# A change to a kernel

A Trainium2 kernel in raw Bass. Each change is traced through the code before it is run; then its result is given, and at the end why.

## The inputs

The reference program's inputs, by name, type and shape:

~~~text
x: float32 [32, 128, 512]
ctx_512: float32 [32, 128, 128]
g_xattn: float32 [1]
g_ffn: float32 [1]
L0_ffn_Wg1: float32 [8, 512]
L0_ffn_Wg2: float32 [8, 8]
L0_ffn_Wup: float32 [8, 256, 512]
L0_ffn_bup: float32 [8, 256]
L0_ffn_Wdown: float32 [8, 512, 256]
L0_ffn_bdown: float32 [8, 512]
~~~

## The kernel

This version passes the check below. Parts that the changes do not touch are left out, as marked.

~~~python
import concourse.bass as bass
from concourse import mybir
from contextlib import ExitStack
F32 = mybir.dt.float32
F32R = mybir.dt.float32r
BF16 = mybir.dt.bfloat16
I32 = mybir.dt.int32
U32 = mybir.dt.uint32
ALU = mybir.AluOpType
ACT = mybir.ActivationFunctionType
X_AXIS = mybir.AxisListType.X
P = 128
B, S, D = 32, 128, 512
KV, G, HD = 8, 4, 16
H = KV * G
E, HE = 8, 256
DC, HC = D // P, HE // P
PAIRS = KV // 2
ROWS32 = 2 * HD
HALF = G * P
SEG = tuple(range(8, B + 1, 2))
# ... lines 22 to 31 left out
TILES = 2 * B + E - 1
EARLY = 2 * SEG[0] - (E - 1)
MIDDLE = 2 * SEG[KNOWN - 1]
PARTS = ((0, MIDDLE), (MIDDLE, TILES))
LATE = B - 4
WCHUNK = 512
WCOLS = E * (DC * HE + HC * D)
# ... lines 39 to 44 left out
O_LOAD, O_NORM, O_S, O_ST, O_OUT, O_GATE, O_ROUTE, O_SLOT = range(8)
# ... lines 46 to 50 left out
RING = 4
LOADS = 4
def valid(b, n=B):
    return not isinstance(b, int) or 0 <= b < n
def wait(eng, sem, value):
    if not isinstance(value, int) or value > 0:
        eng.wait_ge(sem, value)
# ... lines 58 to 75 left out
def block_kernel(nc, x_d, ctx_d, gx_d, gf_d, wg1_d, wg2_d, w_d, bup_d, bdn_d, out_d):
    slots_d = nc.dram_tensor("slots", (ROWS, D), F32, kind="Internal").ap()
# ... lines 78 to 80 left out
    with top:
        def sb(name, shape, dt, stack=top):
            return stack.enter_context(nc.sbuf_tensor(name, shape, dt))
        def sem(name):
            return top.enter_context(nc.semaphore(name))
        slot_all = sb("slot_all", [P, 2 * B], F32)
        gap_all = sb("gap_all", [P, B], F32)
        filled = sb("filled", [P, (B + 1) * E], F32)
        ends = sb("ends", [P, E], I32)
        tick = sb("tick", [P, 1], F32)
        tock = sb("tock", [P, 3], F32)
        ident_f = sb("ident_f", [P, P], F32)
# ... lines 93 to 97 left out
        w_hi = sb("w_hi", [P, WCOLS], F32R, p12)
        w_lo = sb("w_lo", [P, WCOLS], F32R, p12)
# ... lines 100 to 110 left out
        wst = sb("wst", [P, WCHUNK], F32, p1)
        x_in = [sb(f"x_in{i}", [P, D], F32, p1) for i in range(2)]
# ... lines 113 to 118 left out
        o_sb = sb("o_sb", [P, G * S], F32, p1)
# ... lines 120 to 127 left out
        before = sb("before", [P, P], BF16, p1)
        ones_b = sb("ones_b", [P, P], BF16, p1)
        spin = sb("spin", [P, D], BF16, p1)
        wg1 = sb("wg1", [P, DC * E], F32, p1)
        wg2 = sb("wg2", [E, E], F32, p1)
        st_n = sb("st_n", [P, 6], F32, p1)
        mv_n = sb("mv_n", [P, 2], F32, p1)
        ve_n = sb("ve_n", [P, 1], F32, p1)
        rs_n = sb("rs_n", [P, 1], F32, p1)
        st_o = sb("st_o", [P, 6], F32, p1)
        mv_o = sb("mv_o", [P, 2], F32, p1)
        ve_o = sb("ve_o", [P, 1], F32, p1)
        rs_o = sb("rs_o", [P, 1], F32, p1)
        minus_half = sb("minus_half", [P, 1], F32, p1)
        eps = sb("eps", [P, 1], F32, p1)
        rden = sb("rden", [P, G * 4], F32, p1)
        th_sb = sb("th_sb", [E, S], F32, p1)
        lg_sb = [sb(f"lg_sb{i}", [P, E], F32, p1) for i in range(2)]
# ... lines 146 to 150 left out
        m12 = [sb(f"m12_{i}", [P, E], BF16, p1) for i in range(2)]
        pos = sb("pos", [P, E], F32, p1)
        junk = sb("junk", [P, 3 * E], F32, p1)
        slot_f = sb("slot_f", [P, 2], F32, p1)
        x_res = [sb(f"x_res{i}", [P, D], F32, p1) for i in range(2)]
# ... lines 156 to 188 left out
        s_ps = top.enter_context(nc.psum_tensor("s_ps", [P, 2 * HALF], F32))
        st_ps = top.enter_context(nc.psum_tensor("st_ps", [P, 2 * HALF], F32))
        bank_q, bank_a, bank_b, bank_c = (top.enter_context(nc.psum_tensor(f"bank_{n}", [P, 512], F32)) for n in "qabc")
        bank = [s_ps[:, 0:512], s_ps[:, 512:1024], st_ps[:, 0:512], st_ps[:, 512:1024],
                bank_q[:, :], bank_a[:, :], bank_b[:, :], bank_c[:, :]]
# ... lines 194 to 196 left out
        x_loaded = [sem(f"x_loaded{i}") for i in range(2)]
        c_loaded = [sem(f"c_loaded{i}") for i in range(2)]
        res_loaded = [sem(f"res_loaded{i}") for i in range(2)]
        w_loaded = sem("w_loaded")
        w_hi_done, w_lo_done = sem("w_hi_done"), sem("w_lo_done")
        n_stats, n_mv, n_ve, n_rs, n_done = (sem(f"n_{n}") for n in ("stats", "mv", "ve", "rs", "done"))
        v_done, parity_done, pick_done = sem("v_done"), sem("parity_done"), sem("pick_done")
        qt_done, kt_done, qt_copied, kt_copied = sem("qt_done"), sem("kt_done"), sem("qt_copied"), sem("kt_copied")
# ... lines 205 to 208 left out
        pv_done, o_copied, on_done = sem("pv_done"), sem("o_copied"), sem("on_done")
        rden_done, att_done, res_done = (sem(n) for n in ("rden_done", "att_done", "res_done"))
        res_stored = [sem(f"res_stored{i}") for i in range(2)]
        o_stats, o_mv, o_ve, o_rs, z_done = (sem(n) for n in ("o_stats", "o_mv", "o_ve", "o_rs", "z_done"))
        zt_done, zt_copied, lg1_done, th_done, lg2_done, lg_copied = (
# ... lines 214 to 216 left out
        rank_done, pos_done, run_done, slot_done, sloti_done, slotall_done = (
# ... lines 218 to 238 left out
        def ring2(b, p, per=16):
            return (b - p) * (per // 2) + per
# ... lines 241 to 338 left out
        def _(pool):
# ... lines 340 to 372 left out
            last = g.memset(v_aug[0][:, :].rearrange("p (k c) -> p k c", c=32)[:, :, HD:HD + 1], 1.0)
            for i in range(1, RING):
                last = g.memset(v_aug[i][:, :].rearrange("p (k c) -> p k c", c=32)[:, :, HD:HD + 1], 1.0)
# ... lines 376 to 502 left out
            def rows_of(lo, hi):
                first, last = (SEG[lo - 1] if lo else 0), SEG[hi - 1]
                nj, each = hi - lo, 2 * (last - first) // (hi - lo)
                cols = slice(2 * first, 2 * last)
# ... lines 507 to 510 left out
                then(g.tensor_tensor(
                    c, slot_all[:, cols].rearrange("p (j n) -> p j n", j=nj).unsqueeze(3).to_broadcast(
                        [P, nj, each, PAIR]), per_level(from_slot), ALU.subtract))
                then(g.tensor_scalar(c, c, 0.0, None, ALU.is_ge))
                then(g.tensor_tensor(c, c, per_level(back_by), ALU.mult))
                add_up(c, PAIR, 1)
                then(g.tensor_tensor(shift[:, cols].rearrange("p (j n) -> p j n", j=nj),
                                     slot_all[:, cols].rearrange("p (j n) -> p j n", j=nj), c[:, :, :, 0],
                                     ALU.subtract))
# ... lines 520 to 533 stand in the diff
                    g.tensor_tensor(x_res[p5_][:, :], x_res[p5_][:, :], z[q5][:, :], ALU.add).then_inc(res_done, 1)
                    if TAB0 <= s < TAB0 + 11:
                        if s == TAB0:
                            pool.wait_ge(run_done, SEG[KNOWN - 1])
                        table(0, s - TAB0)
                    pool.wait_ge(o_mv, b5 + 1)
# ... lines 540 to 545 stand in the diff
                    for j in range(2):
# ... lines 547 to 558 stand in the diff
                    g.memset(r_in[0][:, :], 0.0).then_inc(zero_done, 1)
            pipeline(step, STEPS, RING)
            pool.wait_ge(run_done, B)
# ... lines 562 to 565 left out
            for b in range(B - 2, B):
                pool.wait_ge(res_stored[b % 2], ring2(b, b % 2))
# ... lines 568 to 571 left out
            def stored_through(n):
                for p in range(2):
                    pool.wait_ge(y_stored[p], ring2(n - 1 - (n - 1 - p) % 2, p))
            def gather(m, n):
                for j, (y, done, read) in enumerate(((y2, y2_loaded, mix1), (y1, y1_loaded, mix2))):
                    if m - YRING < LATE:
                        wait(pool, read, m - YRING + 1)
# ... lines 579 to 585 left out
            for s in range(TSTEPS):
                for m in mixed_at(s - 2):
# ... lines 588 to 591 left out
                    g.tensor_tensor(r_in[m % RRING][:, :], r_in[m % RRING][:, :], y1[m % YRING][:, :],
                                    ALU.add).then_inc(mix2, 1)
# ... lines 594 to 600 left out
        def _(act):
# ... lines 602 to 605 left out
            act.dma_start(wg2[:, :], wg2_d).then_inc(const_dma, 16)
# ... lines 607 to 610 left out
            def gate_tanh(b):
                act.wait_ge(lg1_done, b + 1)
                wait(act, lg2_done, b)
                a.activation(th_sb[:, :], bank_c[0:E, 0:S], ACT.Tanh).then_inc(th_done, 1)
            def gate_rows(b):
                act.wait_ge(zt_done, b + 1)
                wait(act, lg1_done, b)
                a.activation(z_t[:, :], bank_c[:, :], ACT.Copy).then_inc(zt_copied, 1)
            def step(s, u):
# ... lines 620 to 626 stand in the diff
                    if i == 0:
                        wait(act, pv_done, 2 * b + half - 1)
                    out = probs[:, :].rearrange("t (h k j n) -> t h k j n", h=2, k=2, j=2)[:, half, :, i, :]
                    a.activation(out, st_ps[:, :].rearrange("t (k n) -> t k n", k=2), ACT.Exp,
                                 scale=HD ** -0.5).then_inc(exp_done[half], 1)
                def o_out(b, grp):
                    act.wait_ge(pv_done, 2 * b + grp + 1)
                    wait(act, on_done, 2 * b + grp)
# ... lines 635 to 655 stand in the diff
                    act.wait_ge(kt_done, b1 + 1)
                    wait(act, st_done[1], 2 * (b1 - 4) + 2)
                    for i in range(2):
                        a.activation(k_t[r1][:, i * P:(i + 1) * P], bank_c[:, 0:P], ACT.Copy,
# ... lines 660 to 674 stand in the diff
                act.wait_ge(ht_done, t + 1)
                wait(act, dn_done, t - 1)
                a.activation(hh[p][:, :], bank[4 + p][:, 0:HE], ACT.Copy).then_inc(hh_done, 1)
            def tile_rows(t):
                p = t % 2
                act.wait_ge(ft_done, t + 1)
                wait(act, up_done, t - 1)
                a.activation(zh[p][:, :], bank[p][:, :], ACT.Copy).then_inc(zh_done, 1)
# ... lines 683 to 694 left out
            def tile_tanh(t):
                p = t % 2
                act.wait_ge(u_done, t + 1)
                wait(act, ht_done, t - 1)
                a.activation(t_sb[p][:, :], u_sb[p][:, :], ACT.Tanh, scale=0.5).then_inc(tanh_done, 1)
            def tile_step(s):
# ... lines 701 to 706 left out
                for m in mixed_at(s):
                    if m >= LATE:
                        continue
                    if m == 0:
                        act.wait_ge(coef_step, 4)
# ... lines 712 to 717 stand in the diff
            act.wait_ge(pv_done, 2 * B)
            act.wait_ge(tab_in[0], 32)
            tile_rows(0)
            tile_rows(1)
            gate_rows(B - 1)
# ... lines 723 to 726 left out
            gate_tanh(B - 1)
# ... lines 728 to 733 left out
        def _(dve):
# ... lines 735 to 737 left out
            v.tensor_reduce(parity[:, 1:2], tooth[:, :], X_AXIS, ALU.add).then_inc(parity_done, 1)
            dve.wait_ge(parity_done, 3)
            v.tensor_scalar(parity[:, 0:1], parity[:, 1:2], -1.0, 1.0, ALU.mult, ALU.add).then_inc(parity_done, 1)
# ... lines 741 to 743 left out
            def weights_sum(b, grp):
                o = bank_b[:, :].rearrange("p (g k c) -> p g k c", g=G, c=32)
                dve.wait_ge(on_done, 2 * b + grp + 1)
                v.reciprocal(rden[:, :].rearrange("p (g k) -> p g k", g=G), o[:, :, :, HD]).then_inc(rden_done, 1)
            def attend(b, q, grp):
                o = bank_b[:, :].rearrange("p (g k c) -> p g k c", g=G, c=32)
                dve.wait_ge(rden_done, 2 * b + grp + 1)
                if grp == 0:
                    wait(dve, scattered[q], ring4(b - RING, q, 32))
                v.tensor_tensor(
                    z[q][:, :].rearrange("p (k g d) -> p g k d", g=G, d=HD)[:, :, 4 * grp:4 * grp + 4, :],
                    o[:, :, :, 0:HD],
                    rden[:, :].rearrange("p (g k) -> p g k", g=G).unsqueeze(3).to_broadcast([P, G, 4, HD]),
                    ALU.mult).then_inc(att_done, 1)
# ... lines 758 to 762 left out
            def weights_of_choices(n):
                if n == 0:
                    dve.wait_ge(exp2_done, 1)
                    then(v.tensor_scalar(coef[0][:, :], egap[:, :], 1.0, None, ALU.add))
                if n == 1:
                    then(v.reciprocal(coef[0][:, :], coef[0][:, :]))
                if n == 2:
                    dve.wait_ge(gate_ready, 1)
                    then(v.tensor_scalar(coef[0][:, :], coef[0][:, :], gates[:, 1:2], None, ALU.mult))
                if n == 3:
                    v.tensor_tensor(coef[1][:, :], coef[0][:, :], egap[:, :], ALU.mult).then_inc(coef_step, 1)
# ... lines 774 to 785 stand in the diff
                                       scalar=0.0, op0=ALU.mult, op1=ALU.add,
                                       accum_out=slot_f[:, 0:1]).then_inc(slot_done, 1)
                v.tensor_tensor_reduce(out=junk[:, E:2 * E], in0=m2[p][:, :], in1=pos[:, :], scale=1.0,
                                       scalar=0.0, op0=ALU.mult, op1=ALU.add,
                                       accum_out=slot_f[:, 1:2]).then_inc(slot_done, 1)
            def slots_out(b, q):
# ... lines 792 to 801 stand in the diff
                v.tensor_tensor(gap_all[:, bass.ds(b, 1)], top8[:, 1:2], top8[:, 0:1],
                                ALU.subtract).then_inc(gap_done, 1)
                v.max_index(idx8[:, :], top8[:, :], lg_sb[p][:, :]).then_inc(idx_done, 1)
# ... lines 805 to 810 stand in the diff
                                ALU.is_equal).then_inc(masks_done, 1)
                v.tensor_scalar(m2[p][:, :], e_no[:, :], idxf[:, 1:2], None,
                                ALU.is_equal).then_inc(masks_done, 1)
            def step(s, u):
                b0, p0_ = s - O_LOAD, (u - O_LOAD) % 2
                b1, p1_ = s - O_NORM, (u - O_NORM) % 2
                b2, p2_ = s - O_S, (u - O_S) % 2
# ... lines 818 to 824 stand in the diff
                    dve.wait_ge(s_done, 4 * b2 + j + 1)
                    out = (nmax[p2_][:, :].rearrange("s (g k) -> s g k", g=G)[:, 2 * i:2 * i + 2, 4 * half:4 * half + 4]
                           .rearrange("s g (r c) -> s r g c", r=2))
                    v.tensor_reduce(out, s_ps[:, :].rearrange("s (r g c t) -> s r g c t", r=2, g=2, c=2),
                                    X_AXIS, ALU.max, negate=True).then_inc(max_done, 1)
                if valid(b3):
                    hi, lo = (nm_parts[:, :].rearrange("s (n c) -> s n c", c=HD)[:, :, j:j + 1] for j in range(2))
                    src = nmax[p3_][:, :].unsqueeze(2)
                    dve.wait_ge(max_done, 4 * b3 + 4)
                    wait(dve, nmt_done, b3)
# ... lines 835 to 900 stand in the diff
                if valid(t, TILES) and t not in expert:
                    dve.wait_ge(tab_in[0 if t < MIDDLE else 1], 32)
                    last = min(t + LOADS, MIDDLE if t < MIDDLE else TILES)
                    _, found = nc.values_load_multi_w_load_instructions(
                        tab_e[0:1, t:last], engines=[mybir.EngineType.DVE], min_val=0, max_val=E - 1,
                        skip_runtime_bounds_check_because="an entry counts the true ones of E comparisons, less one")
                    expert.update(zip(range(t, last), found))
            def hidden_rest(t):
                p = t % 2
                dve.wait_ge(hh_done, t + 1)
                wait(dve, dn_done, t - 1)
                v.tensor_tensor(hl[p][:, :], bank[4 + p][:, 0:HE], hh[p][:, :].bitcast(F32),
                                ALU.subtract).then_inc(hl_done, 1)
            def rows_rest(t):
                p = t % 2
                dve.wait_ge(zh_done, t + 1)
                wait(dve, up_done, t - 1)
                v.tensor_tensor(zl[p][:, :], bank[p][:, :], zh[p][:, :].bitcast(F32),
                                ALU.subtract).then_inc(zl_done, 1)
            def biased(t):
                p = t % 2
                if t == 0:
                    dve.wait_ge(bup_loaded, 16)
                dve.wait_ge(up_done, t + 1)
                wait(dve, tanh_done, t - 1)
                v.tensor_tensor(u_sb[p][:, :], bank[2 + p][:, 0:HE], bup[:, bass.ds(expert[t] * HE, HE)],
                                ALU.add).then_inc(u_done, 1)
            def out_rows(t):
# ... lines 929 to 932 left out
                wait(dve, y_stored[p], ring2(t - 2, p))
                v.scalar_tensor_tensor(y_sb[p][:, :], bank[4 + p][:, :], 0.5, bdn[:, bass.ds(expert[t] * D, D)],
                                       ALU.mult, ALU.add).then_inc(y_done, 1)
            def gated(t):
                p = t % 2
                dve.wait_ge(tanh_done, t + 1)
                wait(dve, ht_done, t - 1)
                v.scalar_tensor_tensor(t_sb[p][:, :], t_sb[p][:, :], 1.0, u_sb[p][:, :], ALU.add,
                                       ALU.mult).then_inc(h_done, 1)
            def mixed_late(m):
# ... lines 943 to 945 left out
                v.scalar_tensor_tensor(r_in[r][:, :], y2[y][:, :], coef[1][:, m:m + 1], r_in[r][:, :],
                                       ALU.mult, ALU.add).then_inc(late_half, 1)
                dve.wait_ge(late_half, i + 1)
                dve.wait_ge(y1_loaded[y], 16 * (m // YRING + 1))
                v.scalar_tensor_tensor(r_in[r][:, :], y1[y][:, :], coef[0][:, m:m + 1], r_in[r][:, :],
                                       ALU.mult, ALU.add).then_inc(late_done, 1)
            def tile_step(s):
                if valid(s - 3, TILES):
                    hidden_rest(s - 3)
                if valid(s - 1, TILES):
                    rows_rest(s - 1)
                if valid(s - 2, TILES):
                    biased(s - 2)
# ... lines 959 to 965 left out
                for m in mixed_at(s - 1):
# ... lines 967 to 969 left out
                    dve.wait_ge(scaled, m + 1)
                    dve.wait_ge(y1_loaded[m % YRING], 16 * (m // YRING + 1))
                    v.scalar_tensor_tensor(y1[m % YRING][:, :], y1[m % YRING][:, :], coef[0][:, m:m + 1],
# ... lines 973 to 1000 stand in the diff
            masks(b - 1, 1 - p)
            both_masks(b - 1, 1 - p)
            biased(1)
# ... lines 1004 to 1021 stand in the diff
            v.tensor_copy(ends[:, :], filled[:, B * E:(B + 1) * E]).then_inc(ends_done, 1)
            for s in range(5, TSTEPS):
                tile_step(s)
        @block.tensor
        def _(pe):
            t_ = nc.tensor
            def turn_over(n):
                for _ in range(n):
                    t_.matmul(bank_a[:, :], spin[:, 0:P], spin[:, :], start=True, stop=True)
# ... lines 1031 to 1034 left out
            def gate_first(b):
                if b == 0:
                    pe.wait_ge(const_dma, 64)
                pe.wait_ge(zt_copied, b + 1)
                for c in range(DC):
# ... lines 1040 to 1053 stand in the diff
                last.then_inc(zt_done, 1)
            def step(s, u):
                b1, p1_ = s - O_NORM, (u - O_NORM) % 2
# ... lines 1057 to 1066 stand in the diff
                    wait(pe, o_copied, 2 * b + grp)
                    for j in range(4):
                        k = 4 * grp + j
                        last = t_.matmul(bank_a[32 * j:32 * j + 32, :], v_aug[r][:, 32 * k:32 * k + 32],
# ... lines 1071 to 1081 stand in the diff
                    over = 1 - half
                    def part(gg):
                        for rr in range(2):
                            row, g_ = ROWS32 * (2 * half + rr), 2 * i + gg
                            last = t_.matmul(s_ps[:, HALF * rr + 2 * P * gg:HALF * rr + 2 * P * (gg + 1)],
                                             q_t[r2][row:row + ROWS32, P * g_:P * (g_ + 1)],
                                             k_t[r2][row:row + ROWS32, :], start=True, stop=True,
                                             tile_position=(row, 0))
                        return last
                    if valid(b2):
                        if j == 0:
                            pe.wait_ge(qt_copied, b2 + 1)
                            pe.wait_ge(kt_copied, 2 * b2 + 2)
                        wait(pe, max_done, 4 * b2 + j)
                        part(0)
                    if valid(b):
                        if i == 1:
                            pe.wait_ge(exp_done[over], 2 * b + 1)
                        elif over == 1:
                            pe.wait_ge(exp_done[0], 2 * b + 2)
                        elif valid(b - 1):
                            pe.wait_ge(exp_done[1], 2 * b)
                        if over == 0 and i == 0:
                            pe.wait_ge(nmt_copied, b + 1)
                        for rr in range(2):
                            row = ROWS32 * (2 * over + rr)
                            t_.matmul(st_ps[:, HALF * rr:HALF * (rr + 1)],
                                      k_t[r][row:row + ROWS32, P * i:P * (i + 1)],
                                      q_t[r][row:row + ROWS32, :], start=True, stop=False, tile_position=(row, 0))
                    if valid(b2):
                        part(1).then_inc(s_done, 1)
                    if valid(b):
                        for rr in range(2):
                            row = ROWS32 * (2 * over + rr)
                            last = t_.matmul(st_ps[:, HALF * rr:HALF * (rr + 1)], pick[i][row:row + ROWS32, :],
                                             nm_t[p][row:row + ROWS32, :], start=False, stop=True,
# ... lines 1118 to 1127 stand in the diff
                    for g_ in range(G):
# ... lines 1129 to 1158 stand in the diff
                    pe.wait_ge(n_done, b1 + 1)
                    if valid(b3):
                        pe.wait_ge(nmt_copied, b3 + 1)
                    elif valid(b2):
                        pe.wait_ge(qt_copied, b2 + 1)
                    for g_ in range(G):
                        last = t_.transpose(bank_q[:, P * g_:P * g_ + P], q_perm[:, P * g_:P * g_ + P], ident_f[:, :])
                    last.then_inc(qt_done, 1)
                    if s < O_OUT:
                        turn_over(SPIN_NEXT)
# ... lines 1169 to 1184 stand in the diff
                p, r = t % 2, t % RING
                pe.wait_ge(tile_loaded[r], ring4(t, r, 16))
                for c in range(DC):
                    last = t_.transpose(bank[p][:, P * c:P * c + P], z_s[r][:, P * c:P * c + P], ident_f[:, :])
                last.then_inc(ft_done, 1)
            def hidden(t):
                p = t % 2
                pe.wait_ge(h_done, t + 1)
                wait(pe, y_done, t - 1)
                for c in range(HC):
                    last = t_.transpose(bank[4 + p][:, P * c:P * c + P], t_sb[p][:, P * c:P * c + P], ident_f[:, :])
                last.then_inc(ht_done, 1)
            def up(t):
# ... lines 1198 to 1200 left out
                for c in range(DC):
# ... lines 1202 to 1204 left out
                    last = t_.matmul(o, zl[p][:, P * c:P * c + P], w_hi[:, cols], start=False, stop=(c == DC - 1))
                last.then_inc(up_done, 1)
            def down(t):
# ... lines 1208 to 1210 left out
                for c in range(HC):
                    cols = bass.ds(expert[t] * (HC * D) + (DOWN0 + c * D), D)
                    t_.matmul(o, hh[p][:, P * c:P * c + P], w_hi[:, cols], start=(c == 0), stop=False)
                    t_.matmul(o, hh[p][:, P * c:P * c + P], w_lo[:, cols], start=False, stop=False)
                    last = t_.matmul(o, hl[p][:, P * c:P * c + P], w_hi[:, cols], start=False, stop=(c == HC - 1))
                last.then_inc(dn_done, 1)
# ... lines 1217 to 1221 left out
            def tile_step(s):
# ... lines 1223 to 1226 left out
                    hidden(s - 3)
                if valid(s - 2, TILES):
                    up(s - 2)
# ... lines 1230 to 1247 stand in the diff
            pe.wait_ge(z_done, B)
            pe.wait_ge(lg_copied, b)
            gate_rows(b % RING)
            tile_rows(2)
            up(1)
# ... lines 1253 to 1264 stand in the diff
def kernel(x, ctx_512, g_xattn, g_ffn, L0_ffn_Wg1, L0_ffn_Wg2, L0_ffn_Wup, L0_ffn_bup, L0_ffn_Wdown, L0_ffn_bdown):
    import numpy as np
    import concourse.bacc as bacc
# ... lines 1268 to 1271 left out
    w = np.concatenate([up, down], axis=1).reshape(P, WCOLS // WCHUNK, WCHUNK).transpose(1, 0, 2)
    data = {
        "x": x, "ctx_512": ctx_512, "g_xattn": g_xattn, "g_ffn": g_ffn,
        "wg1": np.asarray(L0_ffn_Wg1).reshape(E, DC, P).transpose(2, 1, 0).reshape(P, DC * E),
        "wg2": np.asarray(L0_ffn_Wg2).T,
# ... lines 1277 to 1290 left out
~~~

## The check

Each version is built for the chip and then run in the instruction-level simulator with its race detector on. The run must end, and the outputs must be finite and agree with the reference within bounds. A version can fail by a data race, a semaphore race, a deadlock, NaN or inf, wrong values, a read of memory that it has not written, or a refusal by the build. The simulator fills memory that was never written with NaN and refuses most reads of bytes that still belong to an earlier tile. The race detector takes semaphore waits and drains, with what follows from them, as order. Queue order serves between TensorE's matmuls and transposes, except in the row-tile case below; on another engine it does not order a compute instruction's write after an earlier compute instruction's read, whatever the distance. It also counts as data races, when nothing orders them, two engines on one PSUM bank and 32-partition quadrant, reads included; two matmuls from different row tiles of one tiling mode into one bank and quadrant; and two Pool instructions in which different Q7 cores both read or both write the same 16 partitions, the cores being counted from each operand's start partition. A wait on an engine's compute instruction covers its earlier compute instructions. Most reads of SBUF or PSUM bytes last written under another tensor's name are refused, padding included.

## Change 1, to the kernel above

~~~diff
--- before.py
+++ after.py
@@ -520,14 +520,8 @@
                 g.tensor_copy(rows_all[:, cols], shift[:, cols]).then_inc(rows_done, 1)
             def step(s, u):
                 b0 = s - O_LOAD
-                b1 = s - O_NORM
                 b5, p5_, q5 = s - O_GATE, (u - O_GATE) % 2, (u - O_GATE) % RING
                 b7, q7 = s - O_SLOT, (u - O_SLOT) % RING
-                if valid(b1):
-                    pool.wait_ge(w_hi_done, b1 + 1)
-                    g.tensor_tensor(w_lo[:, bass.ds(b1 * WCHUNK, WCHUNK)], wst[:, :],
-                                    w_hi[:, bass.ds(b1 * WCHUNK, WCHUNK)].bitcast(F32),
-                                    ALU.subtract).then_inc(w_lo_done, 1)
                 if valid(b5):
                     pool.wait_ge(res_loaded[p5_], ring2(b5, p5_))
                     pool.wait_ge(att_done, 2 * b5 + 2)
@@ -540,6 +534,16 @@
                     g.tensor_tensor(ve_o[:, :], mv_o[:, 1:2], eps[:, :], ALU.add).then_inc(o_ve, 1)
                     pool.wait_ge(o_ve, b5 + 1)
                     g.tensor_tensor(rs_o[:, :], ve_o[:, :], minus_half[:, :], ALU.pow).then_inc(o_rs, 1)
+                if valid(b0):
+                    pool.wait_ge(n_mv, b0 + 1)
+                    wait(pool, n_done, b0)
+                    g.tensor_tensor(ve_n[:, :], mv_n[:, 1:2], eps[:, :], ALU.add).then_inc(n_ve, 1)
+                    pool.wait_ge(n_ve, b0 + 1)
+                    g.tensor_tensor(rs_n[:, :], ve_n[:, :], minus_half[:, :], ALU.pow).then_inc(n_rs, 1)
+                    pool.wait_ge(w_hi_done, b0 + 1)
+                    g.tensor_tensor(w_lo[:, bass.ds(b0 * WCHUNK, WCHUNK)], wst[:, :],
+                                    w_hi[:, bass.ds(b0 * WCHUNK, WCHUNK)].bitcast(F32),
+                                    ALU.subtract).then_inc(w_lo_done, 1)
                 if valid(b7):
                     pool.wait_ge(sloti_done, b7 + 1)
                     hold(0, b7)
@@ -547,12 +551,6 @@
                         g.indirect_dma_start(
                             out=slots_d, out_offset=bass.IndirectOffsetOnAxis(ap=slot_i[q7][:, j:j + 1], axis=0),
                             in_=z[q7][:, :], in_offset=None).then_inc(scattered[q7], 16)
-                if valid(b0):
-                    pool.wait_ge(n_mv, b0 + 1)
-                    wait(pool, n_done, b0)
-                    g.tensor_tensor(ve_n[:, :], mv_n[:, 1:2], eps[:, :], ALU.add).then_inc(n_ve, 1)
-                    pool.wait_ge(n_ve, b0 + 1)
-                    g.tensor_tensor(rs_n[:, :], ve_n[:, :], minus_half[:, :], ALU.pow).then_inc(n_rs, 1)
                 if s == SOLO:
                     pool.wait_ge(st_done[1], 2 * B)
                     pool.wait_ge(on_done, 2 * B)
@@ -620,7 +618,6 @@
                 b1, p1_, r1 = s - O_NORM, (u - O_NORM) % 2, (u - O_NORM) % RING
                 b3, p3_ = s - O_ST, (u - O_ST) % 2
                 b4 = s - O_OUT
-                b5 = s - O_GATE
                 b6 = s - O_ROUTE
                 def exps(b, half, i):
                     act.wait_ge(st_done[half], 2 * b + i + 1)
@@ -635,21 +632,26 @@
                     a.activation(o_sb[:, :], bank_a[:, :], ACT.Copy).then_inc(o_copied, 1)
                 if valid(b4):
                     exps(b4, 1, 0)
+                if valid(b6):
+                    gate_rows(b6)
                 if valid(b3):
                     act.wait_ge(nmt_done, b3 + 1)
                     wait(act, st_done[1], 2 * (b3 - 2) + 2)
                     a.activation(nm_t[p3_][:, :], bank_q[:, :].bitcast(BF16)[:, 0:D], ACT.Copy).then_inc(nmt_copied, 1)
-                if valid(b6):
-                    gate_tanh(b6)
-                if valid(b4):
-                    exps(b4, 1, 1)
-                    o_out(b4, 0)
                 if valid(b1):
                     act.wait_ge(c_loaded[p1_], ring2(b1, p1_))
                     wait(act, pv_done, 2 * (b1 - 3))
                     a.activation(v_aug[r1][:, :].rearrange("p (k c) -> p k c", c=32)[:, :, 0:HD],
                                  c_in[p1_][:, :].rearrange("p (k d) -> p k d", d=HD), ACT.Copy,
                                  scale=gates[:, 0:1]).then_inc(v_done, 1)
+                if valid(b4):
+                    exps(b4, 1, 1)
+                    o_out(b4, 0)
+                if valid(b6):
+                    gate_tanh(b6)
+                if valid(s):
+                    act.wait_ge(w_loaded, 16 * (s + 1))
+                    a.activation(w_hi[:, bass.ds(s * WCHUNK, WCHUNK)], wst[:, :], ACT.Copy).then_inc(w_hi_done, 1)
                 if valid(b3):
                     exps(b3, 0, 0)
                 if valid(b1):
@@ -660,15 +662,10 @@
                                      scale=parity[:, i:i + 1]).then_inc(kt_copied, 1)
                     act.wait_ge(qt_done, b1 + 1)
                     a.activation(q_t[r1][:, :], bank_q[:, :], ACT.Copy).then_inc(qt_copied, 1)
+                if valid(b3):
+                    exps(b3, 0, 1)
                 if valid(b4):
                     o_out(b4, 1)
-                if valid(b3):
-                    exps(b3, 0, 1)
-                if valid(b5):
-                    gate_rows(b5)
-                if valid(s):
-                    act.wait_ge(w_loaded, 16 * (s + 1))
-                    a.activation(w_hi[:, bass.ds(s * WCHUNK, WCHUNK)], wst[:, :], ACT.Copy).then_inc(w_hi_done, 1)
             pipeline(step, SOLO, RING)
             def hidden(t):
                 p = t % 2
@@ -712,6 +709,7 @@
                     act.wait_ge(y2_loaded[m % YRING], 16 * (m // YRING + 1))
                     a.activation(y2[m % YRING][:, :], y2[m % YRING][:, :], ACT.Copy,
                                  scale=coef[1][:, m:m + 1]).then_inc(scaled, 1)
+            gate_rows(B - 2)
             gate_tanh(B - 2)
             act.wait_ge(st_done[1], 2 * B)
             act.wait_ge(qt_done, B)
@@ -774,12 +772,12 @@
             def both_masks(b, p):
                 dve.wait_ge(masks_done, 2 * b + 2)
                 v.tensor_tensor(m12[p][:, :], m1[p][:, :], m2[p][:, :], ALU.add).then_inc(m12_done, 1)
-            def place(b):
+            def place(b, counts):
                 dve.wait_ge(rank_done, b + 1)
                 wait(dve, run_done, b)
-                v.tensor_tensor(pos[:, :], bank_b[:, 0:E], filled[:, bass.ds(b * E, E)], ALU.add).then_inc(pos_done, 1)
+                v.tensor_tensor(pos[:, :], counts[:, 0:E], filled[:, bass.ds(b * E, E)], ALU.add).then_inc(pos_done, 1)
                 v.tensor_tensor(filled[:, bass.ds(b * E + E, E)], filled[:, bass.ds(b * E, E)],
-                                bank_b[:, E:2 * E], ALU.add).then_inc(run_done, 1)
+                                counts[:, E:2 * E], ALU.add).then_inc(run_done, 1)
             def slots(b, p):
                 dve.wait_ge(pos_done, b + 1)
                 v.tensor_tensor_reduce(out=junk[:, 0:E], in0=m1[p][:, :], in1=pos[:, :], scale=1.0,
@@ -792,10 +790,11 @@
                 dve.wait_ge(slot_done, 2 * b + 2)
                 v.tensor_copy(slot_i[q][:, :], slot_f[:, :]).then_inc(sloti_done, 1)
                 v.tensor_copy(slot_all[:, bass.ds(b * 2, 2)], slot_f[:, :]).then_inc(slotall_done, 1)
-            def logits(b, p):
+            def logits(b, p, sums):
                 dve.wait_ge(lg2_done, b + 1)
-                v.tensor_copy(lg_sb[p][:, :], bank_c[:, 0:E]).then_inc(lg_copied, 1)
+                v.tensor_copy(lg_sb[p][:, :], sums[:, 0:E]).then_inc(lg_copied, 1)
             def highest(b, p):
+                dve.wait_ge(lg_copied, b + 1)
                 v.max(top8[:, :], lg_sb[p][:, :]).then_inc(top_done, 1)
             def choices(b, p):
                 dve.wait_ge(top_done, b + 1)
@@ -805,6 +804,10 @@
             def choices_out(b):
                 dve.wait_ge(idx_done, b + 1)
                 v.tensor_copy(idxf[:, :], idx8[:, 0:2]).then_inc(idxf_done, 1)
+            def finished_rows(b, q, p):
+                dve.wait_ge(o_rs, b + 1)
+                v.tensor_scalar(z[q][:, :], x_res[p][:, :], mv_o[:, 0:1], rs_o[:, :], ALU.subtract,
+                                ALU.mult).then_inc(z_done, 1)
             def masks(b, p):
                 dve.wait_ge(idxf_done, b + 1)
                 v.tensor_scalar(m1[p][:, :], e_no[:, :], idxf[:, 0:1], None,
@@ -818,7 +821,7 @@
                 b3, p3_ = s - O_ST, (u - O_ST) % 2
                 b4, q4 = s - O_OUT, (u - O_OUT) % RING
                 b5, p5_, q5 = s - O_GATE, (u - O_GATE) % 2, (u - O_GATE) % RING
-                b6, p6_ = s - O_ROUTE, (u - O_ROUTE) % 2
+                b6, p6_, q6 = s - O_ROUTE, (u - O_ROUTE) % 2, (u - O_ROUTE) % RING
                 b7, p7_, q7 = s - O_SLOT, (u - O_SLOT) % 2, (u - O_SLOT) % RING
                 def maxima(j):
                     half, i = j // 2, j % 2
@@ -835,66 +838,60 @@
                     v.tensor_copy(hi, src).then_inc(nm_hi, 1)
                     dve.wait_ge(nm_hi, b3 + 1)
                     v.tensor_tensor(lo, src, hi, ALU.subtract).then_inc(nm_lo, 1)
+                if valid(b6):
+                    finished_rows(b6, q6, p6_)
                 if valid(b2):
                     maxima(0)
+                if valid(b7):
+                    logits(b7, p7_, bank_a)
                 if valid(b5):
                     weights_sum(b5, 1)
                 if valid(b7):
-                    both_masks(b7, p7_)
+                    highest(b7, p7_)
                 if valid(b5):
                     attend(b5, q5, 1)
-                if valid(b2):
-                    maxima(1)
                 if valid(b1):
                     dve.wait_ge(n_rs, b1 + 1)
                     wait(dve, qt_done, b1)
                     v.tensor_scalar(q_perm[:, :].rearrange("s (g k d) -> s k g d", g=G, d=HD),
                                     x_in[p1_][:, :].rearrange("s (k g d) -> s k g d", g=G, d=HD),
                                     mv_n[:, 0:1], rs_n[:, :], ALU.subtract, ALU.mult).then_inc(n_done, 1)
+                if valid(b2):
+                    maxima(1)
+                if valid(b7):
+                    choices(b7, p7_)
                 if valid(b5):
                     dve.wait_ge(res_done, b5 + 1)
                     v.bn_stats(st_o[:, :], x_res[p5_][:, :]).then_inc(o_stats, 1)
+                if valid(b7):
+                    choices_out(b7)
                 if valid(b5):
                     dve.wait_ge(o_stats, b5 + 1)
+                    v.bn_aggr(mv_o[:, :], st_o[:, :]).then_inc(o_mv, 1)
                 if valid(b7):
-                    place(b7)
-                if valid(b5):
-                    v.bn_aggr(mv_o[:, :], st_o[:, :]).then_inc(o_mv, 1)
-                if valid(b6):
-                    logits(b6, p6_)
+                    masks(b7, p7_)
+                if valid(b0):
+                    dve.wait_ge(x_loaded[p0_], ring2(b0, p0_))
+                    v.bn_stats(st_n[:, :], x_in[p0_][:, :]).then_inc(n_stats, 1)
+                if valid(b7):
+                    both_masks(b7, p7_)
+                if valid(b0):
+                    dve.wait_ge(n_stats, b0 + 1)
+                    v.bn_aggr(mv_n[:, :], st_n[:, :]).then_inc(n_mv, 1)
                 if valid(b2):
                     maxima(2)
                 if valid(b7):
-                    slots(b7, p7_)
-                if valid(b6):
-                    dve.wait_ge(lg_copied, b6 + 1)
-                if valid(b5):
-                    dve.wait_ge(o_rs, b5 + 1)
-                    v.tensor_scalar(z[q5][:, :], x_res[p5_][:, :], mv_o[:, 0:1], rs_o[:, :], ALU.subtract,
-                                    ALU.mult).then_inc(z_done, 1)
-                if valid(b6):
-                    highest(b6, p6_)
+                    place(b7, bank_a)
                 if valid(b4):
                     weights_sum(b4, 0)
                 if valid(b7):
-                    slots_out(b7, q7)
+                    slots(b7, p7_)
                 if valid(b4):
                     attend(b4, q4, 0)
-                if valid(b6):
-                    choices(b6, p6_)
+                if valid(b7):
+                    slots_out(b7, q7)
                 if valid(b2):
                     maxima(3)
-                if valid(b0):
-                    dve.wait_ge(x_loaded[p0_], ring2(b0, p0_))
-                    v.bn_stats(st_n[:, :], x_in[p0_][:, :]).then_inc(n_stats, 1)
-                if valid(b0):
-                    dve.wait_ge(n_stats, b0 + 1)
-                if valid(b6):
-                    choices_out(b6)
-                if valid(b0):
-                    v.bn_aggr(mv_n[:, :], st_n[:, :]).then_inc(n_mv, 1)
-                if valid(b6):
-                    masks(b6, p6_)
             pipeline(step, SOLO, RING)
             expert = {}
             def experts(t):
@@ -973,28 +970,31 @@
                                            y2[m % YRING][:, :], ALU.mult, ALU.add).then_inc(mix1, 1)
             b, p = B - 1, (B - 1) % 2
             experts(0)
+            finished_rows(b - 1, (b - 1) % RING, 1 - p)
             weights_sum(b, 1)
-            both_masks(b - 2, p)
             attend(b, b % RING, 1)
+            logits(b - 2, p, bank_a)
+            highest(b - 2, p)
+            choices(b - 2, p)
             dve.wait_ge(res_done, b + 1)
             v.bn_stats(st_o[:, :], x_res[p][:, :]).then_inc(o_stats, 1)
+            choices_out(b - 2)
             dve.wait_ge(o_stats, b + 1)
-            place(b - 2)
             v.bn_aggr(mv_o[:, :], st_o[:, :]).then_inc(o_mv, 1)
-            logits(b - 1, 1 - p)
-            slots(b - 2, p)
+            masks(b - 2, p)
+            both_masks(b - 2, p)
             dve.wait_ge(st_done[1], 2 * B)
             dve.wait_ge(qt_done, B)
             dve.wait_ge(pv_done, 2 * B)
             rows_rest(0)
-            dve.wait_ge(o_rs, b + 1)
-            v.tensor_scalar(z[b % RING][:, :], x_res[p][:, :], mv_o[:, 0:1], rs_o[:, :], ALU.subtract,
-                            ALU.mult).then_inc(z_done, 1)
+            finished_rows(b, b % RING, p)
+            rows_rest(1)
+            place(b - 2, bank_b)
+            slots(b - 2, p)
             slots_out(b - 2, (b - 2) % RING)
-            rows_rest(1)
-            dve.wait_ge(lg_copied, b)
+            logits(b - 1, 1 - p, bank_c)
+            biased(0)
             highest(b - 1, 1 - p)
-            biased(0)
             choices(b - 1, 1 - p)
             gated(0)
             choices_out(b - 1)
@@ -1004,18 +1004,17 @@
             hidden_rest(0)
             rows_rest(2)
             gated(1)
-            place(b - 1)
+            place(b - 1, bank_b)
             slots(b - 1, 1 - p)
             slots_out(b - 1, (b - 1) % RING)
-            logits(b, p)
-            dve.wait_ge(lg_copied, b + 1)
+            logits(b, p, bank_c)
             highest(b, p)
             choices(b, p)
             choices_out(b)
             masks(b, p)
             both_masks(b, p)
             tile_step(4)
-            place(b)
+            place(b, bank_b)
             slots(b, p)
             slots_out(b, b % RING)
             dve.wait_ge(run_done, B)
@@ -1040,14 +1039,19 @@
                     last = t_.matmul(bank_c[0:E, 0:S], wg1[:, c * E:(c + 1) * E], z_t[:, P * c:P * c + P],
                                      start=(c == 0), stop=(c == DC - 1))
                 last.then_inc(lg1_done, 1)
-            def gate_second(b):
+            def gate_second(b, sums):
                 pe.wait_ge(th_done, b + 1)
-                t_.matmul(bank_c[:, 0:E], th_sb[:, :], wg2[:, :], start=True, stop=True).then_inc(lg2_done, 1)
-            def rank(b, p):
+                t_.matmul(sums[:, 0:E], th_sb[:, :], wg2[:, :], start=True, stop=True).then_inc(lg2_done, 1)
+            def rank(b, p, counts):
                 pe.wait_ge(m12_done, b + 1)
-                t_.matmul(bank_b[:, 0:E], before[:, :], m12[p][:, :], start=True, stop=True)
-                t_.matmul(bank_b[:, E:2 * E], ones_b[:, :], m12[p][:, :], start=True,
+                t_.matmul(counts[:, 0:E], before[:, :], m12[p][:, :], start=True, stop=True)
+                t_.matmul(counts[:, E:2 * E], ones_b[:, :], m12[p][:, :], start=True,
                           stop=True).then_inc(rank_done, 1)
+            def rows_back(b, grp):
+                pe.wait_ge(o_copied, 2 * b + grp + 1)
+                for g_ in range(G):
+                    last = t_.transpose(bank_b[:, P * g_:P * g_ + P], o_sb[:, S * g_:S * g_ + S], ident_f[:, :])
+                last.then_inc(on_done, 1)
             def gate_rows(q):
                 for c in range(DC):
                     last = t_.transpose(bank_c[:, P * c:P * c + P], z[q][:, P * c:P * c + P], ident_f[:, :])
@@ -1057,10 +1061,9 @@
                 b2, r2 = s - O_S, (u - O_S) % RING
                 b3, p3_, r3 = s - O_ST, (u - O_ST) % 2, (u - O_ST) % RING
                 b4, p4_, r4 = s - O_OUT, (u - O_OUT) % 2, (u - O_OUT) % RING
-                b5, q5 = s - O_GATE, (u - O_GATE) % RING
-                b6 = s - O_ROUTE
+                b5 = s - O_GATE
+                b6, q6 = s - O_ROUTE, (u - O_ROUTE) % RING
                 b7, p7_ = s - O_SLOT, (u - O_SLOT) % 2
-                ends = isinstance(s, int)
                 def weighted_sum(b, r, grp):
                     pe.wait_ge(exp_done[grp], 2 * b + 2)
                     pe.wait_ge(v_done, b + 1)
@@ -1071,11 +1074,6 @@
                                          probs[:, k * G * S:(k + 1) * G * S], start=True, stop=True,
                                          tile_position=(0, 32 * j))
                     last.then_inc(pv_done, 1)
-                def rows_back(b, grp):
-                    pe.wait_ge(o_copied, 2 * b + grp + 1)
-                    for g_ in range(G):
-                        last = t_.transpose(bank_b[:, P * g_:P * g_ + P], o_sb[:, S * g_:S * g_ + S], ident_f[:, :])
-                    last.then_inc(on_done, 1)
                 def scores(j):
                     half, i = j // 2, j % 2
                     b, r, p = (b4, r4, p4_) if half == 0 else (b3, r3, p3_)
@@ -1118,10 +1116,14 @@
                                              tile_position=(row, 0))
                         last.then_inc(st_done[over], 1)
                 scores(0)
+                if valid(b7):
+                    pe.wait_ge(o_copied, 2 * b5 + 2)
+                    gate_second(b7, bank_a)
                 if s < O_OUT:
                     turn_over(SPIN_NEXT)
-                if valid(b6):
-                    gate_first(b6)
+                if valid(b5):
+                    pe.wait_ge(att_done, 2 * b5 + 1)
+                    rows_back(b5, 1)
                 if valid(b3):
                     pe.wait_ge(nm_lo, b3 + 1)
                     pe.wait_ge(qt_copied, b2 + 1 if valid(b2) else B)
@@ -1129,30 +1131,33 @@
                         last = t_.transpose(bank_q[:, :].bitcast(BF16)[:, P * g_:P * g_ + P],
                                             nm_parts[:, P * g_:P * g_ + P], ident_b[:, :])
                     last.then_inc(nmt_done, 1)
+                if valid(b6):
+                    pe.wait_ge(z_done, b6 + 1)
+                    pe.wait_ge(kt_copied, 2 * b2 + 2 if valid(b2) else 2 * B)
+                    gate_rows(q6)
                 scores(1)
                 if s < O_OUT:
                     turn_over(SPIN_NEXT)
-                if valid(b7):
-                    pe.wait_ge(att_done, 2 * b5 + 2 if valid(b5) else 2 * B)
-                    rank(b7, p7_)
-                if valid(b6):
-                    gate_second(b6)
-                if valid(b4):
-                    weighted_sum(b4, r4, 0)
-                scores(2)
                 if valid(b4):
                     if valid(b7):
-                        pe.wait_ge(run_done, b7 + 1)
-                    elif valid(b5):
+                        pe.wait_ge(lg_copied, b7 + 1)
+                    weighted_sum(b4, r4, 0)
+                if valid(b6):
+                    gate_first(b6)
+                scores(2)
+                if valid(b7):
+                    pe.wait_ge(o_copied, 2 * b4 + 1)
+                    rank(b7, p7_, bank_a)
+                if valid(b4):
+                    if valid(b5):
                         pe.wait_ge(att_done, 2 * b5 + 2)
                     rows_back(b4, 0)
-                    weighted_sum(b4, r4, 1)
                 if valid(b1):
                     pe.wait_ge(c_loaded[p1_], ring2(b1, p1_))
                     if valid(b6):
-                        pe.wait_ge(lg_copied, b6 + 1)
-                    elif valid(b5 - 1 if ends else 0):
-                        pe.wait_ge(zt_copied, b5)
+                        pe.wait_ge(th_done, b6 + 1)
+                    elif valid(b2):
+                        pe.wait_ge(kt_copied, 2 * b2 + 2)
                     t_.transpose(bank_c[:, 0:P], c_in[p1_][:, :], ident_f[:, :]).then_inc(kt_done, 1)
                     if s < O_OUT:
                         turn_over(SPIN_NEXT)
@@ -1169,16 +1174,10 @@
                 scores(3)
                 if O_S <= s < O_OUT:
                     turn_over(SPIN_NEXT)
-                if valid(b5):
-                    pe.wait_ge(z_done, b5 + 1)
-                    if valid(b1):
-                        pe.wait_ge(kt_copied, 2 * b1 + 2)
-                    elif valid(b6):
-                        pe.wait_ge(lg_copied, b6 + 1)
-                    gate_rows(q5)
                 if valid(b4):
-                    pe.wait_ge(att_done, 2 * b4 + 1)
-                    rows_back(b4, 1)
+                    if valid(b7):
+                        pe.wait_ge(run_done, b7 + 1)
+                    weighted_sum(b4, r4, 1)
             pipeline(step, SOLO, RING)
             expert = {}
             def tile_rows(t):
@@ -1230,18 +1229,23 @@
                 if valid(s - 3, TILES):
                     down(s - 3)
             b, p = B - 1, (B - 1) % 2
+            pe.wait_ge(z_done, b)
+            pe.wait_ge(kt_copied, 2 * B)
+            gate_rows((b - 1) % RING)
+            pe.wait_ge(att_done, 2 * b + 1)
+            rows_back(b, 1)
+            gate_second(b - 2, bank_a)
             gate_first(b - 1)
-            pe.wait_ge(att_done, 2 * B)
-            rank(b - 2, p)
-            gate_second(b - 1)
             pe.wait_ge(max_done, 4 * B)
             pe.wait_ge(qt_copied, B)
             pe.wait_ge(nmt_copied, B)
-            pe.wait_ge(o_copied, 2 * B)
             pe.wait_ge(w_lo_done, B)
             pe.wait_ge(tab_in[0], 32)
             tile_rows(0)
             tile_rows(1)
+            pe.wait_ge(att_done, 2 * B)
+            rank(b - 2, p, bank_b)
+            gate_second(b - 1, bank_c)
             experts(0)
             experts(1)
             up(0)
@@ -1253,12 +1257,12 @@
             hidden(0)
             gate_first(b)
             pe.wait_ge(run_done, b - 1)
-            rank(b - 1, 1 - p)
+            rank(b - 1, 1 - p, bank_b)
             down(0)
-            gate_second(b)
+            gate_second(b, bank_c)
             tile_step(4)
             pe.wait_ge(run_done, b)
-            rank(b, p)
+            rank(b, p, bank_b)
             for s in range(5, TILES + 3):
                 tile_step(s)
 _INS = ["x", "ctx_512", "g_xattn", "g_ffn", "wg1", "wg2", "w", "bup", "bdn"]
~~~

### Trace

1. Hunks in diff order.
- Pool `step`: the `w_lo` subtraction goes from `b1` to `b0`. The `ve_n`/`rs_n` block and `w_lo` now come before the scatter of `b7`.
- ACT `step`: `gate_rows` goes from `b5` to `b6` and near the top. `gate_tanh(b6)` and `w_hi` move, and `exps(b3,0,1)` now precedes `o_out(b4,1)`.
- ACT tail: `gate_rows(B - 2)` is added.
- DVE helpers: `place` and `logits` take a PSUM bank, `highest` gains the `lg_copied` wait, and `finished_rows` is new.
- DVE `step`: finished rows are for `b6`. Logits through masks are for `b7`, with sums and counts in `bank_a`.
- DVE tail: reordered, with banks a, b, c.
- PE helpers: `gate_second` and `rank` take a bank, and `rows_back` is hoisted.
- PE `step`: `gate_second(b7, bank_a)`, `rows_back(b5,1)`, `gate_rows(q6)` and `rank(b7, .., bank_a)` move, and `weighted_sum(b4,1)` goes last.
- PE tail: starts with `gate_rows((b - 1) % RING)`; later calls name their banks.

2. Trip count. The tails treat 29 as the next `b7`, 30 as the next `b6` and 31 as the next `b5`, so `SOLO` is 36. The last loop step is s=35: b4=31, b5=30, b6=29, b7=28, and b0 to b3 are invalid.

3. Pool: can the new wait `w_hi_done, b0 + 1` block for ever? At s=10 ACT writes chunk 10 after `gate_tanh(4)`, which needs `lg1_done` 5 from `gate_first(4)`. That follows `weighted_sum(6,0)` on PE, which needs `lg_copied` 4 from DVE. None of these needs the scatter Pool issues later in step 10: `attend(6,0)` waits only for the scatter of tile 2, issued in step 9. No cycle. `rs_n` for DVE's tile `b1` came from Pool's previous step.

4. Are `mv_o`, `rs_o` and `x_res` safe with `finished_rows(b6)` a step later? At s=10, DVE reads `mv_o` and `rs_o` for tile 4, then `bn_aggr` for tile 5 overwrites `mv_o`. Between them stands `dve.wait_ge(o_stats, b5 + 1)`, a wait on a DVE instruction after the read, so it covers the read. Pool rewrites `rs_o` after `o_mv` 6, which also follows the read. The reload of `x_res` lies in left-out sync lines and is not judged.

5. `mv_n`: `q_perm` for `b1` reads it before `bn_aggr` for `b0` writes it. `dve.wait_ge(n_stats, b0 + 1)` waits on a DVE instruction after that read. Pool's `ve_n` write is held by `n_done >= b0`.

6. `bank_a`, middle trip s=10 (b4=6, b5=5, b7=3). `gate_second(3)` waits `o_copied` 12, the copy of `weighted_sum(5,1)`. `weighted_sum(6,0)` waits `lg_copied` 4. `rank(3)` waits `o_copied` 13, and `weighted_sum(6,1)` waits `run_done` 4, after both DVE reads in `place`. Each change of owner is waited for.

7. `bank_b` at the same trip. `rows_back(5,1)` waits `att_done` 11 and `rows_back(6,0)` waits `att_done` 12. `rden` is rewritten by `weights_sum(6,0)` only after `on_done` 13, which follows that same `att_done` 12. Ordered.

8. `o_sb`: `o_out(6,0)` waits `on_done` 12, posted by `rows_back(5,1)` earlier in the same PE step. `o_out(6,1)` waits `on_done` 13. `exps(b3,0,0)` waits `pv_done` 13, from `weighted_sum(6,0)`, which PE issues before `scores(2)`. No deadlock.

9. `bank_c` in the loop. `gate_rows(q6)` writes the whole bank. Its previous readers are ACT's `kt` copies, covered by `kt_copied, 2 * b2 + 2`, and ACT's `gate_tanh` of the previous step. What covers the tanh? At s=34, `gate_second(27)` stands earlier on PE and runs `pe.wait_ge(th_done, b + 1)`, value 28, the tanh of step 33. That covers it in the loop even once `b1` is invalid. `gate_first` waits `zt_copied`, and the `kt` transpose waits `th_done, b6 + 1`.

10. `bank_c` across the loop's end. At s=35 PE issues `gate_first(29)` into `bank_c[0:E, 0:S]`, and ACT's `gate_tanh(29)` reads it and posts `th_done` 30. The tail then begins:
`pe.wait_ge(z_done, b)` (31), `pe.wait_ge(kt_copied, 2 * B)`, `gate_rows((b - 1) % RING)`.
The transposes write all 512 columns of `bank_c`. The wait for `th_done` 30 sits in `gate_second(b - 2, bank_a)`, which comes after them. Does another wait cover the tanh?

11. ACT's order at s=35: `exps(31,1,0)`, `gate_rows(29)`, `exps(31,1,1)`, `o_out(31,0)`, `gate_tanh(29)`, `o_out(31,1)`. Only `th_done` 30 or `o_copied` 64 (or later ACT counts) would prove the tanh done. PE's waits after `gate_first(29)` are:
- `rank(28)`: `o_copied` 63 and `m12_done` 29;
- `rows_back(31,0)`: `att_done` 62 and `o_copied` 63;
- `weighted_sum(31,1)`: `run_done` 29, `exp_done[1]` 64, `v_done` and `o_copied` 63 (from `2 * b + grp`).

`exp_done[1]` 64 and `o_copied` 63 both come from ACT instructions before the tanh. `kt_copied` 64 was posted at step 32. `o_copied` 64 is first asked for in `rows_back(b, 1)`, also after the transposes.

12. Does `z_done` 31 carry the order indirectly? `finished_rows(30)` on DVE waits `o_rs` 31 from Pool, which waits `o_mv` 31, `att_done` 62 and `res_loaded`. `w_hi_done` is not asked for at s=35, since `b0` is invalid. DVE's step 35 waits on `on_done` 63 and `rank_done` 29, which lead back to `o_copied` 63. `experts(0)` waits `tab_in[0]`, whose tables rest on `run_done` counts reachable from tiles up to 28, hence on tanhs up to 28. No printed path reaches `gate_tanh(29)`.

13. The tanh reads partitions 0 to 7, columns 0 to 127 of `bank_c`, while the transposes write all 128 partitions there. The access is on one bank and quadrant and on the same bytes. The Trainium skill's PSUM page says a TensorE write and a ScalarE access on one bank and quadrant at once raise a collision and are not arbitrated. PE's queue order does not bind ACT.

14. Rest of the tail. `rank(29, bank_b)` follows `att_done` 64. `gate_second(30, bank_c)` waits `th_done` 31, and `gate_first(31)` later waits `zt_copied`. ACT's `gate_rows(30)` and `gate_tanh(30)` have their counts from PE in order: `zt_done` 31, `lg2_done` 30, `lg1_done` 31. No stall turns up.

15. Weighing. The loop is well fenced and no deadlock shows. The tail places `gate_rows(30)` before the only waits that prove `gate_tanh(29)` finished. This lack of order exists on every schedule, so the race detector should report a data race on `bank_c` between ACT's read and PE's transposes.

Verdict before the run: it fails with a data race (chance of passing: 6 in 100).

### Result

The version failed with a data race.

~~~text
PsumBankConflict: PSUM bank conflict (core 0): PE WRITE(bank_c) and the earlier Activation READ(bank_c) both use PSUM bank 7, partitions 0-31, and nothing orders them: the earlier instruction is Activation instruction #448 and engine PE is only synchronized with Activation instructions through #447.
Prior Instruction I-3407 : ACT Activation wait:S[lg2_done]>=29 out=[dt.float32@th_sb_set:[[128, 8], [1, 128]]] in=[dt.float32@bank_c_set:[[512, 8], [1, 128]], 0, 1, 0] func=ActivationFunctionType.Tanh  update:S[th_done]++1
Current Instruction I-12456 :  PE Matmult wait:S[kt_copied]>=64 out=[dt.float32@bank_c_set:[[512, 128], [1, 128]]] in=[dt.float32@ident_f_set:[[128, 128], [1, 128]], dt.float32@z2_set:[[512, 128], [1, 128]]] start_tensor_calc=True stop_tensor_calc=True is_transpose=True tile_size=(128, 128) tile_position=(0, 0) 
~~~

## Trying a fix

Steps 10 to 12 found this fault. `lg2_done` >= 29 marks Activation instruction #448 as `gate_tanh(29)`; PE, ordered only through #447, issues the transposes of `gate_rows((b - 1) % RING)` into `bank_c`, PSUM bank 7. They need `th_done` 30, which is `b - 1`.

~~~diff
--- before.py
+++ after.py
@@ -1232,4 +1232,5 @@
             pe.wait_ge(z_done, b)
             pe.wait_ge(kt_copied, 2 * B)
+            pe.wait_ge(th_done, b - 1)
             gate_rows((b - 1) % RING)
             pe.wait_ge(att_done, 2 * b + 1)
~~~

With `th_done` at 30, the tanh of tile 29 has finished before any transpose writes `bank_c`. It cannot stall: that tanh needs `lg1_done` 30 and `lg2_done` 29, both from PE matmuls of the last loop step. `gate_second(b - 2, bank_a)` asks for the same count soon afterwards. The other printed bank changes in the tail recount as ordered. The remaining risk is a second fault in left-out load or table lines, hidden by this stop. Chance of passing: 88 in 100.

The patched version passed the check.

The run confirms that waiting for `th_done` 30 before the tail's first `gate_rows` clears the message, and that no second fault stood behind it; the patched version was not run on a chip. The patch cures the fault. It gives up only the overlap that was the race, since `gate_second(b - 2, bank_a)` asks for the same count later on PE, and all of the change stays.

## Why change 1 failed

The deciding rule comes from the check: two engines on one PSUM bank and quadrant need a semaphore order, reads included. On a chip, by the Trainium skill's PSUM page, a TensorE write beside a ScalarE read there is not arbitrated and the read can return wrong data. Whether the two would overlap in time was not run.

Before the change, PE ran `gate_second(b6)`, with its wait for `th_done` 30, ahead of `gate_rows(q5)` at s=35.

The trace in hindsight. The forecast was right, and steps 10 to 12 decided it. Step 12's remark on `tab_in[0]` leans on table lines and a `KNOWN` that are left out; the message settles that no order came that way. The orderings claimed in steps 5, 7 and 9 are borne out by the patched version, which adds one wait in the tail and leaves those lines as they were. The second fault that the try's forecast allowed for did not appear.

To carry over. When a software-pipelined stage moves by a step and its last trips are unrolled into a tail, recheck each first write to a shared PSUM bank in the tail: the wait that covered the previous reader inside the loop may now come after the write.
